# A change to a kernel

A Trainium2 kernel in Tile for eight cores. Each change is traced through the code before it is run; then its result is given, and at the end why.

## The inputs

From the reference program:

~~~python
kernel_name = 'mk_adaln_d1_jaxref_r4_bf691c'
~~~

The reference program's inputs, by name, type and shape, before any split over the cores:

~~~text
L0_attn_x: bfloat16 [8, 1024, 256]
L0_attn_ln_w: bfloat16 [256]
L0_attn_ln_b: bfloat16 [256]
L0_attn_in_proj_w: bfloat16 [256, 1312]
L0_attn_conv_w: bfloat16 [768, 4]
L0_attn_conv_b: bfloat16 [768]
L0_attn_dt_bias: bfloat16 [32]
L0_attn_A_log: bfloat16 [32]
L0_attn_D_skip: bfloat16 [32]
L0_attn_rms_w: bfloat16 [512]
L0_attn_out_proj_w: bfloat16 [512, 256]
L0_attn_mlp_w1: bfloat16 [256, 1024]
L0_attn_mlp_b1: bfloat16 [1024]
L0_attn_mlp_w2: bfloat16 [1024, 256]
L0_attn_mlp_b2: bfloat16 [256]
L0_ffn_w1_w: bfloat16 [1024, 256]
L0_ffn_w1_s: bfloat16 [1024]
L0_ffn_w2_w: bfloat16 [1024, 256]
L0_ffn_w2_s: bfloat16 [1024]
L0_ffn_h1_w: bfloat16 [1024, 1024]
L0_ffn_h1_s: bfloat16 [1024]
L0_ffn_h2_w: bfloat16 [1024, 1024]
L0_ffn_h2_s: bfloat16 [1024]
L0_ffn_w3_w: bfloat16 [256, 1024]
L0_ffn_w3_s: bfloat16 [256]
L0_c: bfloat16 [8, 256]
L0_wmod: bfloat16 [256, 1536]
~~~

## The kernel

This version passes the check below.

~~~python
import numpy as np
import ml_dtypes
from concourse import mybir
BF = mybir.dt.bfloat16
F32 = mybir.dt.float32
ACT = mybir.ActivationFunctionType
OP = mybir.AluOpType
G8 = [list(range(8))]
ALL = ("core_a", "core_b", "hbm")
BLK = (1, 2, 2, 2, 1)
NB = len(BLK)
TI = tuple(sum(BLK[:b]) for b in range(NB))
def input_shard_spec():
    return {
        "L0_attn_x": (ALL, None, None),
        "L0_c": (ALL, None),
        "L0_ffn_w1_w": (ALL, None),
        "L0_ffn_w2_w": (ALL, None),
        "L0_ffn_h1_w": (ALL, None),
        "L0_ffn_h2_w": (ALL, None),
        "L0_ffn_w3_w": (ALL, None),
    }
def _consts():
    k = np.arange(128)
    kk, ii = k[:, None], k[None, :]
    half = (kk // 64) == (ii // 64)
    ident = kk == ii
    tri64 = (kk <= ii) & half
    after = kk > ii
    ones = np.ones((128, 128), bool)
    first = np.broadcast_to(kk < 64, (128, 128))
    after1 = (kk > ii) & (kk < 64)
    ind = np.repeat(kk % 8 == np.arange(8)[None, :], 128, axis=1)
    gm = (kk % 64) <= np.arange(64)[None, :]
    c16 = np.concatenate([np.asarray(a, np.float32) for a in
                          (ident, tri64, after, ones, first, after1, ind, gm)], axis=1)
    s = (k // 8) % 4
    negb = -(s % 2).astype(np.float32)
    mv = (s < 2).astype(np.float32)
    c32 = np.stack([negb, mv, 1 - mv, mv - 1, mv], axis=1).astype(np.float32)
    return c16.astype(ml_dtypes.bfloat16), c32
def kernel(tc, ins, outs):
    nc = tc.nc
    out = outs[0]
    x_d = ins["L0_attn_x"]
    cst = tc.alloc_tile_pool(name="cst", bufs=1)
    wk = tc.alloc_tile_pool(name="wk", bufs=2)
    wk1 = tc.alloc_tile_pool(name="wk1", bufs=1)
    pd = tc.alloc_tile_pool(name="pd", bufs=2, space=_psum())
    pf = tc.alloc_tile_pool(name="pf", bufs=3, space=_psum())
    ps = tc.alloc_tile_pool(name="ps", bufs=3, space=_psum())
    def T(shape, dt, name, tag=None):
        return cst.tile(shape, dt, name=name, tag=tag or name)
    def bc(ap, axis, n):
        a = ap.unsqueeze(axis)
        shp = list(a.shape)
        shp[axis] = n
        return a.to_broadcast(shp)
    xs = T([128, 8, 256], BF, "xs")
    xv = x_d[0].rearrange("(i p) d -> p i d", p=128)
    nc.sync.dma_start(xs[:, 0:1, :], xv[:, 0:1, :])
    crow = T([128, 2], BF, "crow")
    nc.scalar.dma_start(crow[:], ins["L0_c"][:, :].rearrange("o (k p) -> p (o k)", p=128))
    wmod = T([128, 2, 1536], BF, "wmod", "x1")
    wmv = ins["L0_wmod"][:, :].rearrange("(k p) n -> p k n", p=128)
    nc.sync.dma_start(wmod[:, :, 0:512], wmv[:, :, 0:512])
    c16n, c32n = _consts()
    c16_d = nc.inline_tensor(c16n, name="c16_const")
    c32_d = nc.inline_tensor(c32n, name="c32_const")
    c16 = T([128, 1856], BF, "c16")
    c32 = T([128, 5], F32, "c32")
    nc.scalar.dma_start(c16[:, 0:768], c16_d[:, 0:768])
    ident = c16[:, 0:128]
    tri64, after, ones, first, after1 = (c16[:, 128 * j:128 * j + 128] for j in range(1, 6))
    ind = c16[:, 768:1792].rearrange("p (h i) -> p h i", h=8)
    gm = c16[:, 1792:1856]
    R_LW, R_LB, R_CB, R_RMS, R_B1, R_S1, R_S2, R_H1, R_H2, R_S3, R_B2 = 0, 2, 4, 10, 14, 22, 30, 38, 46, 54, 56
    nrow = 58
    rows = T([64, 128], BF, "rows")
    def rowload(eng, key, r0, n):
        eng.dma_start(rows[r0:r0 + n, :], ins[key][:].rearrange("(r c) -> r c", c=128))
    def rowb(key, n, name, eng):
        t = T([128, n], BF, name)
        eng.dma_start(t[:], ins[key][:].unsqueeze(0).to_broadcast([128, n]))
        return t
    w_in = T([128, 2, 1312], BF, "w_in")
    w_iv = ins["L0_attn_in_proj_w"][:, :].rearrange("(k p) n -> p k n", p=128)
    nc.sync.dma_start(w_in[:, :, 512:1312], w_iv[:, :, 512:1312])
    rowload(nc.gpsimd, "L0_attn_ln_w", R_LW, 2)
    rowload(nc.gpsimd, "L0_attn_ln_b", R_LB, 2)
    rowload(nc.gpsimd, "L0_attn_conv_b", R_CB, 6)
    dtb = rowb("L0_attn_dt_bias", 32, "dtb", nc.gpsimd)
    alog = rowb("L0_attn_A_log", 32, "alog", nc.gpsimd)
    cwr = T([6, 128, 4], BF, "cwr")
    nc.sync.dma_start(cwr[:], ins["L0_attn_conv_w"][:, :].rearrange("(r c) k -> r c k", c=128))
    nat = T([128, 2, 1024], BF, "nat", "x2")
    nat1 = wk1.tile([128, 2, 256], BF, name="nat1", tag="g2")
    nat3 = wk1.tile([32, 1024], BF, name="nat3", tag="hg")
    nc.sync.dma_start(nat1[:, 0, :], ins["L0_ffn_w1_w"][:, :])
    nc.sync.dma_start(nat1[:, 1, :], ins["L0_ffn_w2_w"][:, :])
    nc.sync.dma_start(nat[:, 0, :], ins["L0_ffn_h1_w"][:, :])
    nc.sync.dma_start(nat[:, 1, :], ins["L0_ffn_h2_w"][:, :])
    nc.sync.dma_start(nat3[:], ins["L0_ffn_w3_w"][:, :])
    nc.sync.dma_start(xs[:, 1:3, :], xv[:, 1:3, :])
    nc.sync.dma_start(c16[:, 768:1856], c16_d[:, 768:1856])
    nc.sync.dma_start(c32[:], c32_d[:, :])
    nc.sync.dma_start(w_in[:, :, 0:512], w_iv[:, :, 0:512])
    dsk = T([4, 8], BF, "dsk")
    nc.sync.dma_start(dsk[:], ins["L0_attn_D_skip"][:].rearrange("(r c) -> r c", c=8))
    rowload(nc.sync, "L0_attn_rms_w", R_RMS, 4)
    for key, r0 in (("L0_attn_mlp_b1", R_B1), ("L0_ffn_w1_s", R_S1),
                    ("L0_ffn_w2_s", R_S2), ("L0_ffn_h1_s", R_H1), ("L0_ffn_h2_s", R_H2)):
        rowload(nc.sync, key, r0, 8)
    rowload(nc.sync, "L0_ffn_w3_s", R_S3, 2)
    rowload(nc.sync, "L0_attn_mlp_b2", R_B2, 2)
    nc.sync.dma_start(wmod[:, :, 512:1536], wmv[:, :, 512:1536])
    wo = T([128, 4, 256], BF, "wo")
    nc.sync.dma_start(wo[:], ins["L0_attn_out_proj_w"][:, :].rearrange("(k p) n -> p k n", p=128))
    m1 = T([128, 2, 1024], BF, "m1")
    nc.sync.dma_start(m1[:], ins["L0_attn_mlp_w1"][:, :].rearrange("(k p) n -> p k n", p=128))
    m2 = T([128, 8, 256], BF, "m2")
    nc.sync.dma_start(m2[:], ins["L0_attn_mlp_w2"][:, :].rearrange("(k p) n -> p k n", p=128))
    nc.sync.dma_start(xs[:, 3:8, :], xv[:, 3:8, :])
    cols = T([128, 64], F32, "cols")
    kcol = T([128, 32], F32, "kcol")
    modb = T([128, 3, 256], BF, "modb")
    gw = T([128, 256], F32, "gw")
    gab2 = T([128, 256], BF, "gab2")
    mcol = T([128, 8], F32, "mcol")
    hres = T([128, 8, 256], BF, "hres")
    xn1 = T([128, 8, 256], BF, "xn1")
    XT = T([128, 2, 1024], BF, "XT")
    dtv = T([128, 8, 32], F32, "dtv")
    dah = T([128, 8, 4, 4, 8], BF, "dah")
    dal = T([128, 8, 4, 4, 8], BF, "dal")
    S = T([128, 512], BF, "S")
    dD = T([128, 4, 128], BF, "dD")
    dC = T([128, 6, 4, 128], BF, "dC")
    Ar = T([128, 32], F32, "Ar")
    cT = T([128, 2], BF, "cT")
    cB = T([128, 2, 128], BF, "cB")
    xpad = []
    for i in range(2):
        t = T([128, 16, 96], BF, f"xpad{i}")
        nc.vector.memset(t[:], 0.0)
        xpad.append(t)
    nh = T([128, 2], F32, "nh")
    nc.vector.memset(nh[:], -0.5)
    def rstd_of(mv, n, name):
        r = wk.tile([128, 2], F32, name=name + "r")
        v = wk.tile([128, 2], F32, name=name + "v")
        nc.gpsimd.tensor_scalar(v[:, 0:n], mv, 1e-5, None, op0=OP.add)
        nc.gpsimd.tensor_tensor(r[:, 0:n], v[:, 0:n], nh[:, 0:n], op=OP.pow)
        return r
    def ln_stats(src, n, name):
        st = wk.tile([128, 2, 6], F32, name=name + "st")
        mv = wk.tile([128, 2, 2], F32, name=name + "mv")
        for i in range(n):
            nc.vector.bn_stats(st[:, i, :], src[:, i, :])
            nc.vector.bn_aggr(mv[:, i, :], st[:, i, :])
        return mv, rstd_of(mv[:, 0:n, 1], n, name)
    def ln_apply(dst, src, n, stats):
        mv, r = stats
        for i in range(n):
            nc.vector.tensor_scalar(dst[:, i, :], src[:, i, :], mv[:, i, 0:1], r[:, i:i + 1],
                                    op0=OP.subtract, op1=OP.mult)
    def layernorm(dst, src, n, name):
        ln_apply(dst, src, n, ln_stats(src, n, name))
    def to_channels(dst, src, n, scale, bias, act=False):
        for k in range(2):
            tp = ps.tile([128, 2, 128], BF, name="tp", tag="sm")
            for i in range(n):
                nc.tensor.transpose(tp[:, i, :], src[:, i, 128 * k:128 * k + 128], ident)
            tv = tp[:, 0:n, :].rearrange("p a b -> p (a b)")
            if act:
                nc.scalar.activation(dst(k), tv, ACT.Identity, scale=scale(k), bias=bias(k))
            else:
                nc.vector.tensor_scalar(dst(k), tv, scale(k), bias(k), op0=OP.mult, op1=OP.add)
    def tap(m, k):
        return kcol[:, 8 + 6 * k + m:9 + 6 * k + m]
    def lnw(k):
        return cols[:, R_LW + k:R_LW + k + 1]
    def lnb(k):
        return cols[:, R_LB + k:R_LB + k + 1]
    def mod_rows(j):
        mp = pf.tile([128, 2, 256], F32, name="mp", tag="ff")
        for kt in range(2):
            nc.tensor.matmul(mp[:].rearrange("p a b -> p (a b)"), lhsT=cB[:, kt, :],
                             rhs=wmod[:, kt, 512 * j:512 * j + 512], start=kt == 0, stop=kt == 1)
        return mp
    def prep0():
        nc.scalar.activation(cT[:], crow[:], ACT.Silu)
        nc.vector.tensor_copy(cB[:], bc(cT[:], 2, 128))
        return mod_rows(0)
    def prep1():
        rps = ps.tile([128, 64], BF, name="rps", tag="sm")
        nc.tensor.transpose(rps[:, 0:10], rows[0:10, :], ident[0:10, 0:10])
        nc.vector.tensor_copy(cols[:, 0:10], rps[:, 0:10])
        kps = ps.tile([128, 64], BF, name="kps", tag="sm")
        for k in range(4):
            nc.tensor.transpose(kps[:, 8 + 6 * k:14 + 6 * k], cwr[:, :, k], ident[0:6, 0:6])
        nc.vector.tensor_copy(kcol[:, 8:32], kps[:, 8:32])
    def taps(ms, put):
        for m in ms:
            for k in range(4):
                put(dC[:, m, k, :], ident, tap(m, k))
    def on_act(o, i, sc):
        nc.scalar.activation(o, i, ACT.Copy, scale=sc)
    def on_dve(o, i, sc):
        nc.vector.tensor_scalar(o, i, sc, None, op0=OP.mult)
    def on_pool(o, i, sc):
        nc.gpsimd.tensor_scalar(o, i, sc, None, op0=OP.mult)
    def prep2():
        rps = ps.tile([128, 64], BF, name="rps", tag="sm")
        nc.tensor.transpose(rps[:, 0:nrow], rows[0:nrow, :], ident[0:nrow, 0:nrow])
        nc.scalar.copy(cols[:, 10:nrow], rps[:, 10:nrow])
        dsk16 = T([4, 8, 16], BF, "dsk16")
        nc.gpsimd.tensor_copy(dsk16[:], bc(dsk[:], 2, 16))
        kps = ps.tile([128, 64], BF, name="kps", tag="sm")
        nc.tensor.transpose(kps[:, 0:4], dsk16[:].rearrange("p a b -> p (a b)"), ident[0:4, 0:4])
        nc.scalar.copy(kcol[:, 0:4], kps[:, 0:4])
        for t in range(4):
            on_act(dD[:, t, :], ident, kcol[:, t:t + 1])
    def prep3():
        mc = ps.tile([128, 4, 2], F32, name="mc", tag="sm")
        for j in range(8):
            for kt in range(2):
                nc.tensor.matmul(mc[:, j // 2, j % 2:j % 2 + 1], lhsT=wmod[:, kt, 512 + 128 * j:640 + 128 * j],
                                 rhs=cT[:, kt:kt + 1], start=kt == 0, stop=kt == 1)
        ms4 = T([128, 4, 2], F32, "ms4")
        nc.vector.tensor_copy(ms4[:], mc[:])
        nc.vector.tensor_copy(mcol[:, 0:4:2], ms4[:, 1, :])
        nc.vector.tensor_scalar(mcol[:, 4:8:2], ms4[:, 2, :], 1.0, None, op0=OP.add)
        ga, gb = ms4[:, 0:4:3, :], T([128, 2, 2], F32, "gates")
        mg = T([128, 2, 2], F32, "mg")
        nc.vector.tensor_scalar(mg[:], ga, -1.0, 0.25, op0=OP.mult, op1=OP.max)
        nc.vector.tensor_tensor(mg[:], mg[:], ga, op=OP.max)
        sg = T([128, 2, 2], F32, "sg")
        nc.vector.tensor_scalar(sg[:], ga, 0.0, 2.0, op0=OP.is_ge, op1=OP.mult)
        nc.vector.scalar_tensor_tensor(gb[:], sg[:], -1.0, mg[:], op0=OP.add, op1=OP.mult)
        gv = T([128, 4, 2], F32, "gv")
        gh = T([128, 2], BF, "gh")
        nc.vector.tensor_copy(gv[:, 0, :], gb[:, 0, :])
        nc.vector.tensor_tensor(gv[:, 1, :], gb[:, 0, :], cols[:, R_B2:R_B2 + 2], op=OP.mult)
        nc.vector.tensor_tensor(gv[:, 2, :], gb[:, 1, :], cols[:, R_S3:R_S3 + 2], op=OP.mult)
        nc.vector.tensor_copy(gh[:], gv[:, 2, :])
        nc.vector.tensor_tensor(gv[:, 3, :], gv[:, 2, :], gh[:], op=OP.subtract)
        yield
        dg = wk1.tile([128, 4, 2, 128], BF, name="dg", tag="a")
        for v in range(4):
            for k in range(2):
                on_act(dg[:, v, k, :], ident, gv[:, v, k:k + 1])
        br = pf.tile([128, 2, 256], F32, name="br", tag="ff")
        bw = pf.tile([128, 256], F32, name="bw", tag="ff")
        for v in range(2):
            nc.tensor.matmul(br[:, v, :], lhsT=ones, rhs=dg[:, v, :, :].rearrange("p a b -> p (a b)"), start=True, stop=True)
        for v in range(2, 4):
            nc.tensor.matmul(bw[:], lhsT=ones, rhs=dg[:, v, :, :].rearrange("p a b -> p (a b)"), start=v == 2, stop=v == 3)
        nc.scalar.copy(modb[:, 2, :], br[:, 0, :])
        nc.scalar.copy(gab2[:], br[:, 1, :])
        nc.scalar.copy(gw[:], bw[:])
        yield
    mineA = wk1.tile([128, 2, 2, 128], BF, name="mineA", tag="a")
    mineB = T([128, 2, 8, 128], BF, "mineB", "x3")
    mineC = T([128, 8, 32], BF, "mineC")
    gA = T([128, 8, 512], BF, "gA")
    gB1 = T([128, 8, 1024], BF, "gB1")
    gB2 = T([128, 8, 1024], BF, "gB2")
    gC = T([128, 8, 256], BF, "gC")
    def gather(*pairs):
        with tc.collective(replica_groups=G8, shared_outs=[d[:] for d, _ in pairs], sems=len(pairs)) as cc:
            for (dst, src), recv in zip(pairs, cc.sems):
                cc.remote_dma_broadcast_einops(dst[:], src, remote_sem=recv, repeat="R p f -> S p R f")
            for (dst, src), recv in zip(pairs, cc.sems):
                cc.wait_inc(recv, 16, acquire=[dst[:]])
    def weights():
        ta = pf.tile([128, 4, 128], BF, name="ta", tag="ff")
        for w in range(2):
            for k in range(2):
                nc.tensor.transpose(ta[:, 2 * w + k, :], nat1[:, w, 128 * k:128 * k + 128], ident)
        nc.scalar.copy(mineA[:].rearrange("p a b c -> p (a b) c"), ta[:])
        yield
        for w in range(2):
            tb = pf.tile([128, 8, 128], BF, name="tb", tag="ff")
            for k in range(8):
                nc.tensor.transpose(tb[:, k, :], nat[:, w, 128 * k:128 * k + 128], ident)
            nc.scalar.copy(mineB[:, w, :, :], tb[:])
            yield
        tcp = pf.tile([128, 8, 32], BF, name="tcp", tag="ff")
        for k in range(8):
            nc.tensor.transpose(tcp[:, k, :], nat3[:, 128 * k:128 * k + 128], ident[0:32, 0:32])
        nc.scalar.copy(mineC[:], tcp[:])
        gather((gA, mineA[:].rearrange("p a b c -> p (a b c)")),
               (gB1, mineB[:, 0, :, :].rearrange("p b c -> p (b c)")),
               (gB2, mineB[:, 1, :, :].rearrange("p b c -> p (b c)")),
               (gC, mineC[:].rearrange("p b c -> p (b c)")))
    def A1(mt, kt):
        return gA[:, mt, 128 * kt:128 * kt + 128]
    def A2(mt, kt):
        return gA[:, mt, 256 + 128 * kt:256 + 128 * kt + 128]
    w3r = gC[:].rearrange("p r (k o) -> p k r o", k=8)
    EX = [dict() for _ in range(NB)]
    def norms(b):
        n, i0 = BLK[b], TI[b]
        hn = wk.tile([128, 2, 256], BF, name="hn")
        st = ln_stats(xs[:, i0:i0 + n, :], n, "la")
        yield
        ln_apply(hn, xs[:, i0:i0 + n, :], n, st)
        mp = EX[b].pop("mp", None)
        if mp is not None:
            nc.vector.scalar_tensor_tensor(hn[:, 0, :], mp[:, 1, :], 1.0, hn[:, 0, :], op0=OP.add, op1=OP.mult)
            nc.vector.tensor_tensor(hres[:, 0, :], hn[:, 0, :], mp[:, 0, :], op=OP.add)
        else:
            nc.vector.tensor_tensor(hn[:, 0:n], hn[:, 0:n], bc(modb[:, 1, :], 1, n), op=OP.mult)
            nc.vector.tensor_tensor(hres[:, i0:i0 + n, :], hn[:, 0:n], bc(modb[:, 0, :], 1, n), op=OP.add)
        hm = wk.tile([128, 2, 256], BF, name="hm")
        st = ln_stats(hres[:, i0:i0 + n, :], n, "lb")
        yield
        ln_apply(hm, hres[:, i0:i0 + n, :], n, st)
        if 0 < b < 4:
            yield
        to_channels(lambda k: XT[:, k, 128 * i0:128 * (i0 + n)], hm, n, lnw, lnb, act=b in (2, 3))
        if 0 < b < 4:
            yield
        dps = ps.tile([128, 2, 32], F32, name="dps", tag="sm")
        for i in range(n):
            for k in range(2):
                nc.tensor.matmul(dps[:, i, :], lhsT=XT[:, k, 128 * (i0 + i):128 * (i0 + i) + 128],
                                 rhs=w_in[:, k, 1280:1312], start=k == 0, stop=k == 1)
        nc.vector.tensor_tensor(dtv[:, i0:i0 + n, :], dps[:, 0:n], bc(dtb[:], 1, n), op=OP.add)
        yield
    def softplus(i0, i1):
        nc.scalar.activation(dtv[:, i0:i1, :], dtv[:, i0:i1, :], ACT.Softplus)
    def decay(b):
        n, i0 = BLK[b], TI[b]
        i1 = i0 + n
        ve = nc.vector
        da = wk1.tile([128, 2, 32], F32, name="da")
        ve.tensor_tensor(da[:, 0:n], dtv[:, i0:i1, :], bc(Ar[:], 1, n), op=OP.mult)
        ve.tensor_scalar(da[:, 0:n], da[:, 0:n], -87.0, None, op0=OP.max)
        for i in range(n):
            dav = bc(da[:, i, :].rearrange("p (r q) -> p r q", q=8), 2, 4)
            ve.tensor_copy(dah[:, i0 + i], dav)
            ve.tensor_tensor(dal[:, i0 + i], dav, dah[:, i0 + i], op=OP.subtract)
    def pre(b):
        n, i0 = BLK[b], TI[b]
        cs = ps.tile([128, 2, 128], F32, name="cs", tag="sm")
        for i in range(n):
            nc.tensor.matmul(cs[:, i, :], lhsT=dah[:, i0 + i].rearrange("p r s q -> p (r s q)"), rhs=tri64,
                             start=True, stop=False)
            nc.tensor.matmul(cs[:, i, :], lhsT=dal[:, i0 + i].rearrange("p r s q -> p (r s q)"), rhs=tri64,
                             start=False, stop=True)
        chi = wk1.tile([128, 2, 128], BF, name="chi")
        nc.vector.tensor_copy(chi[:, 0:n], cs[:, 0:n])
        W = wk1.tile([128, 2, 128], BF, name="W")
        nc.vector.scalar_tensor_tensor(W[:, 0:n], chi[:, 0:n], c32[:, 0:1], cs[:, 0:n], op0=OP.mult, op1=OP.add)
        LT = wk.tile([128, 2, 128], BF, name="LT")
        nc.vector.tensor_scalar(LT[:, 0:n], W[:, 0:n], c32[:, 3:4], c32[:, 4:5], op0=OP.mult, op1=OP.add)
        V = wk1.tile([128, 2, 128], BF, name="V")
        nc.vector.tensor_scalar(V[:, 0:n], W[:, 0:n], c32[:, 1:2], c32[:, 2:3], op0=OP.mult, op1=OP.add)
        Rr = []
        for i in range(n):
            R = wk.tile([128, 8, 128], BF, name="Rr")
            nc.vector.tensor_tensor(R[:], bc(V[:, i, :], 1, 8), ind, op=OP.mult)
            Rr.append(R)
        EX[b].update(LT=LT, Rr=Rr)
    def exps(b):
        n, i0 = BLK[b], TI[b]
        e = EX[b]
        LT = e["LT"]
        cu = ps.tile([128, 2, 5, 32], F32, name="cu", tag="sm")
        for j, lw in enumerate((tri64, after, ones, first, after1)):
            for src, st in ((dah, True), (dal, False)):
                nc.tensor.matmul(cu[:, 0:n, j, :].rearrange("p n (r q) -> p n r q", q=8), lhsT=lw,
                                 rhs=src[:, i0:i0 + n, :, 0, :], start=st, stop=not st)
        ed = wk.tile([128, 2, 5, 32], F32, name="ed")
        nc.scalar.activation(ed[:, 0:n].rearrange("p n a b -> p (n a b)"),
                             cu[:, 0:n].rearrange("p n a b -> p (n a b)"), ACT.Exp)
        e["ed"] = ed
        e["MT"] = [[] for _ in range(n)]
        yield
        for i in range(n):
            for r in range(0, 4, 2):
                MT = wk.tile([128, 16, 64], BF, name="MT", bufs=4)
                df = [pd.tile([128, 512], F32, name=f"df{rr}", tag="diff") for rr in range(2)]
                for rr in range(2):
                    q0 = 32 * (r + rr)
                    for jh in range(2):
                        nc.tensor.matmul(
                            df[rr][64 * jh:64 * jh + 64, :], lhsT=LT[q0:q0 + 32, i, 64 * jh:64 * jh + 64],
                            rhs=e["Rr"][i][q0:q0 + 32, :, 64 * jh:64 * jh + 64],
                            start=True, stop=True, tile_position=(q0, 64 * jh))
                for rr in range(2):
                    nc.scalar.activation(MT[:, 8 * rr:8 * rr + 8, :].rearrange("p h i -> p (h i)"), df[rr][:], ACT.Exp)
                e["MT"][i].append(MT)
                yield
    def inproj(b):
        n, i0 = BLK[b], TI[b]
        tb = 128 * n
        xpre = wk.tile([128, 6, 4 + 256], BF, name="xpre")
        if b == 0:
            nc.vector.memset(xpre[:, :, 0:4], 0.0)
        else:
            pt = 128 * BLK[b - 1]
            nc.gpsimd.tensor_copy(xpre[:, :, 0:4], EX[b - 1]["xpre"][:, :, pt:pt + 4])
        EX[b]["xpre"] = xpre
        for m in (4, 0, 2):
            mmp = pf.tile([128, 2, 256], F32, name="mmp", tag="ff")
            for j in range(2):
                for k in range(2):
                    nc.tensor.matmul(mmp[:, j, 0:tb], lhsT=w_in[:, k, 512 + 128 * (m + j):640 + 128 * (m + j)],
                                     rhs=XT[:, k, 128 * i0:128 * i0 + tb], start=k == 0, stop=k == 1)
            nc.scalar.copy(xpre[:, m:m + 2, 4:4 + tb], mmp[:, :, 0:tb])
            yield
    def conv(b):
        n, i0 = BLK[b], TI[b]
        tb = 128 * n
        e = EX[b]
        xpre = e["xpre"]
        xc = wk.tile([128, 6, 256], BF, name="xc")
        zs = wk.tile([128, 4, 256], BF, name="zs")
        e["xc"], e["zs"] = xc, zs
        for m in (4, 0, 2):
            cp = pd.tile([128, 2, 256], F32, name="cp", tag="diff")
            for j in range(2):
                for k in range(4):
                    nc.tensor.matmul(cp[:, j, 0:tb], lhsT=dC[:, m + j, k, :], rhs=xpre[:, m + j, 1 + k:1 + k + tb],
                                     start=k == 0, stop=k == 3)
            for j in range(2):
                nc.scalar.activation(xc[:, m + j, 0:tb], cp[:, j, 0:tb], ACT.Silu,
                                     bias=cols[:, R_CB + m + j:R_CB + m + j + 1])
            yield
        for m in range(0, 4, 2):
            mmp = pd.tile([128, 2, 256], F32, name="cp", tag="diff")
            for j in range(2):
                for k in range(2):
                    nc.tensor.matmul(mmp[:, j, 0:tb], lhsT=w_in[:, k, 128 * (m + j):128 + 128 * (m + j)],
                                     rhs=XT[:, k, 128 * i0:128 * i0 + tb], start=k == 0, stop=k == 1)
            nc.scalar.activation(zs[:, m:m + 2, 0:tb], mmp[:, :, 0:tb], ACT.Silu)
            yield
    def scan_a(b, i):
        e = EX[b]
        xc = e["xc"]
        if True:
            c = TI[b] + i
            t0 = 128 * i
            hs = [slice(t0, t0 + 64), slice(t0 + 64, t0 + 128)]
            xp = ps.tile([128, 5, 128], BF, name="xp", tag="sm")
            for t in range(4):
                nc.tensor.transpose(xp[:, t, :], xc[:, t, t0:t0 + 128], ident)
            nc.tensor.transpose(xp[:, 4, :], xc[:, 4, t0:t0 + 128], ident)
            xq = xpad[c % 2]
            xqw = xq[:].rearrange("p h (a e) -> p h a e", a=2)[:, :, :, 0:16]
            nc.vector.tensor_tensor(xqw, xp[:, 0:4, :].rearrange("p t (h a e) -> p (t h) a e", a=2, e=16),
                                    bc(dtv[:, c, :].rearrange("p (h a) -> p h a", a=2), 3, 16), op=OP.mult)
            Bt = wk.tile([128, 128], BF, name="Bt")
            nc.vector.tensor_copy(Bt[:], xp[:, 4, :])
            gp = ps.tile([128, 128], F32, name="gp", tag="sm")
            for jh in range(2):
                nc.tensor.matmul(gp[64 * jh:64 * jh + 64, 0:64], lhsT=xc[:, 4, hs[jh]], rhs=xc[:, 5, hs[jh]],
                                 start=True, stop=True, tile_position=(0, 64 * jh), skip_group_check=True)
            nc.tensor.matmul(gp[0:64, 64:128], lhsT=xc[:, 4, hs[0]], rhs=xc[:, 5, hs[1]],
                             start=True, stop=True, tile_position=(0, 0), skip_group_check=True)
            GT = wk.tile([128, 64], BF, name="GT")
            nc.vector.tensor_tensor(GT[:], gp[:, 0:64], gm, op=OP.mult)
            GO = wk.tile([64, 64], BF, name="GO")
            nc.vector.tensor_copy(GO[:], gp[0:64, 64:128])
            e["ch", i] = dict(xq=xq, xqw=xqw, Bt=Bt, GT=GT, GO=GO)
    def scan_x(b, i):
        e = EX[b]
        ed = e["ed"]
        h = e["ch", i]
        xqw = h["xqw"]
        if True:
            c = TI[b] + i
            def edh(j, p=128):
                return bc(ed[0:p, i, j, :].rearrange("p (h a) -> p h a", a=2), 3, 16)
            xd = None
            if c < 7:
                xd = wk.tile([128, 16, 2, 16], BF, name="xd")
                nc.gpsimd.tensor_tensor(xd[:], xqw, edh(1), op=OP.mult)
            xv = wk.tile([64, 16, 2, 16], BF, name="xv")
            nc.gpsimd.tensor_tensor(xv[:], xqw[0:64], edh(4, 64), op=OP.mult)
            h.update(xd=xd, xv=xv)
    def scan_s(b, i):
        e = EX[b]
        ed = e["ed"]
        if True:
            c = TI[b] + i
            S1 = Sd = None
            if c > 0:
                S1 = wk.tile([128, 512], BF, name="S1")
                nc.gpsimd.tensor_tensor(S1[:].rearrange("p (h e) -> p h e", e=16),
                                        S[:].rearrange("p (h e) -> p h e", e=16), bc(ed[:, i, 3, :], 2, 16), op=OP.mult)
            if 0 < c < 7:
                Sd = wk.tile([128, 32, 16], F32, name="Sd", bufs=1)
                nc.gpsimd.tensor_tensor(Sd[:], S[:].rearrange("p (h e) -> p h e", e=16),
                                        bc(ed[:, i, 2, :], 2, 16), op=OP.mult)
            e["st", i] = (S1, Sd)
    def scan_m(b, i):
        GT = EX[b]["ch", i]["GT"]
        for MT in EX[b]["MT"][i]:
            nc.vector.tensor_scalar(MT[:], MT[:], 1.0, None, op0=OP.min)
        for MT in EX[b]["MT"][i]:
            nc.vector.tensor_tensor(MT[:], MT[:], bc(GT[:], 1, 16), op=OP.mult)
    def scan_b(b, i):
        e = EX[b]
        xc, ed = e["xc"], e["ed"]
        h = e["ch", i]
        S1, Sd = e["st", i]
        xd, xv, Bt, GO = h["xd"], h["xv"], h["Bt"], h["GO"]
        if True:
            c = TI[b] + i
            t0 = 128 * i
            hs = [slice(t0, t0 + 64), slice(t0 + 64, t0 + 128)]
            yop = ps.tile([128, 512], F32, name="yop", tag="sm")
            lo_p = 0 if c > 0 else 64
            if c > 0:
                nc.tensor.matmul(yop[0:64, :], lhsT=xc[:, 5, hs[0]], rhs=S[:], start=True, stop=True,
                                 tile_position=(0, 0))
                nc.tensor.matmul(yop[64:128, :], lhsT=xc[:, 5, hs[1]], rhs=S1[:], start=True, stop=False,
                                 tile_position=(0, 64))
            nc.tensor.matmul(yop[64:128, :], lhsT=GO[:], rhs=xv[:].rearrange("p h a e -> p (h a e)"),
                             start=c == 0, stop=True, tile_position=(0, 64))
            yo = wk.tile([128, 32, 16], BF, name="yo")
            if c == 0:
                nc.gpsimd.memset(yo[0:64], 0.0)
            nc.vector.tensor_tensor(yo[lo_p:128], yop[lo_p:128].rearrange("p (h e) -> p h e", e=16),
                                    bc(ed[lo_p:128, i, 0, :], 2, 16), op=OP.mult)
            if c < 7:
                sp = ps.tile([128, 512], F32, name="sp", tag="sm")
                nc.tensor.matmul(sp[:], lhsT=Bt[:], rhs=xd[:].rearrange("p h a e -> p (h a e)"), start=True, stop=True)
                if c == 0:
                    nc.vector.tensor_copy(S[:], sp[:])
                else:
                    nc.vector.tensor_tensor(S[:], Sd[:].rearrange("p h e -> p (h e)"), sp[:], op=OP.add)
            h["yo"] = yo
    def gated_a(b, i):
        e = EX[b]
        xc, zs = e["xc"], e["zs"]
        if True:
            t0 = 128 * i
            h = e["ch", i]
            xq, MTs, yo = h["xq"], e["MT"][i], h["yo"]
            yps = [ps.tile([128, 4, 64], F32, name=f"yp{jh}", tag="sm") for jh in range(2)]
            for t in range(4):
                for par in range(2):
                    for s in range(4):
                        pr = 4 * t + s
                        hd = 2 * pr + par
                        for jh in range(2):
                            q0 = 64 * jh
                            nc.tensor.matmul(yps[jh][32 * s:32 * s + 32, t, :],
                                             lhsT=xq[q0:q0 + 64, pr, 32 * par:32 * par + 32],
                                             rhs=MTs[hd // 16][q0:q0 + 64, hd % 16, :],
                                             start=(t == 0 and par == 0), stop=False,
                                             skip_group_check=True, tile_position=(q0, 32 * s))
            yg = wk.tile([128, 4, 128], BF, name="yg")
            for jh in range(2):
                sl = slice(t0 + 64 * jh, t0 + 64 * jh + 64)
                for t in range(4):
                    nc.tensor.matmul(yps[jh][:, t, :], lhsT=dD[:, t, :], rhs=xc[:, t, sl], start=False,
                                     stop=False, skip_group_check=True)
                for t in range(4):
                    nc.tensor.matmul(yps[jh][:, t, :], lhsT=yo[:, 8 * t:8 * t + 8, :].rearrange("p h e -> p (h e)"),
                                     rhs=ident[:, 64 * jh:64 * jh + 64], start=False, stop=t == 3,
                                     skip_group_check=True)
                nc.vector.tensor_tensor(yg[:, :, 64 * jh:64 * jh + 64], yps[jh][:], zs[:, :, sl], op=OP.mult)
            y2 = wk.tile([128, 4, 128], BF, name="y2")
            nc.gpsimd.tensor_tensor(y2[:], yg[:], yg[:], op=OP.mult)
            h["yg"], h["y2"] = yg, y2
    def gated_b(b, i):
        e = EX[b]
        h = e["ch", i]
        yg, y2 = h["yg"], h["y2"]
        if i == 0:
            e["o2"] = wk.tile([128, 2, 256], BF, name="o2")
        o2 = e["o2"]
        if True:
            c = TI[b] + i
            op_ = ps.tile([128, 257], F32, name="op_", tag="sm")
            for t in range(4):
                nc.tensor.matmul(op_[:, 0:256], lhsT=yg[:, t, :], rhs=wo[:, t, :], start=t == 0, stop=t == 3)
            for t in range(4):
                nc.tensor.matmul(op_[:, 256:257], lhsT=y2[:, t, :], rhs=ones[:, 0:1], start=t == 0, stop=t == 3)
            ms = wk.tile([128, 1], F32, name="ms")
            nc.vector.tensor_scalar(ms[:], op_[:, 256:257], 1.0 / 512, None, op0=OP.mult)
            rs = rstd_of(ms[:], 1, "rs")
            nc.vector.scalar_tensor_tensor(o2[:, i, :], op_[:, 0:256], rs[:, 0:1], hres[:, c, :],
                                           op0=OP.mult, op1=OP.add)
    def norm2(b):
        n, i0 = BLK[b], TI[b]
        e = EX[b]
        h2 = wk.tile([128, 2, 256], BF, name="h2", tag="hn")
        layernorm(h2, e["o2"], n, "lc")
        e["h2"] = h2
    def tr2(b):
        n = BLK[b]
        i0 = TI[b]
        h2T = wk.tile([128, 2, 256], BF, name="h2T")
        to_channels(lambda k: h2T[:, k, 0:128 * n], EX[b]["h2"], n, lnw, lnb, act=b == 0)
        EX[b]["h2T"] = h2T
    def mlp1(b):
        tb = 128 * BLK[b]
        e = EX[b]
        h2T = e["h2T"]
        a = wk1.tile([128, 8, 256], BF, name="a")
        e["a"] = a
        for m in range(0, 8, 2):
            if b > 1 and m % 4 == 0:
                mmp = pd.tile([128, 2, 256], F32, name="cp", tag="diff")
            else:
                mmp = pf.tile([128, 2, 256], F32, name="mmp", tag="ff")
            for j in range(2):
                for k in range(2):
                    nc.tensor.matmul(mmp[:, j, 0:tb], lhsT=m1[:, k, 128 * (m + j):128 + 128 * (m + j)],
                                     rhs=h2T[:, k, 0:tb], start=k == 0, stop=k == 1)
            for j in range(2):
                nc.scalar.activation(a[:, m + j, 0:tb], mmp[:, j, 0:tb], ACT.Relu,
                                     bias=cols[:, R_B1 + m + j:R_B1 + m + j + 1])
            yield
    def base(b):
        n, i0 = BLK[b], TI[b]
        EX[b]["xb"] = xb = wk.tile([128, 2, 256], BF, name="xb")
        nc.gpsimd.tensor_tensor(xb[:, 0:n], xs[:, i0:i0 + n, :], bc(gab2[:], 1, n), op=OP.add)
    def mlp2(b):
        n, i0 = BLK[b], TI[b]
        e = EX[b]
        o2, a = e["o2"], e["a"]
        xb = e["xb"]
        for i in range(n):
            c = i0 + i
            mo = pf.tile([128, 256], F32, name="mo", tag="ff")
            for k in range(8):
                nc.tensor.matmul(mo[:], lhsT=a[:, k, 128 * i:128 * i + 128], rhs=m2[:, k, :],
                                 start=k == 0, stop=k == 7)
            at = wk.tile([128, 256], BF, name="at")
            nc.vector.tensor_tensor(at[:], mo[:], o2[:, i, :], op=OP.add)
            nc.vector.tensor_tensor(at[:], at[:], modb[:, 2, :], op=OP.mult)
            nc.vector.tensor_tensor(xn1[:, c, :], at[:], xb[:, i, :], op=OP.add)
            yield
        h3 = wk.tile([128, 2, 256], BF, name="h3", tag="hm")
        st = ln_stats(xn1[:, i0:i0 + n, :], n, "ld")
        yield
        ln_apply(h3, xn1[:, i0:i0 + n, :], n, st)
        e["h3"] = h3
    def tr3(b):
        n = BLK[b]
        h3T = wk.tile([128, 2, 256], BF, name="h3T")
        to_channels(lambda k: h3T[:, k, 0:128 * n], EX[b]["h3"], n, lambda k: mcol[:, 4 + 2 * k:5 + 2 * k],
                    lambda k: mcol[:, 2 * k:2 * k + 1])
        EX[b]["h3T"] = h3T
    def ffn1(b):
        tb = 128 * BLK[b]
        h3T = EX[b]["h3T"]
        hg = wk1.tile([128, 8, 256], BF, name="hg")
        EX[b]["hg"] = hg
        for m in range(8):
            uv = pf.tile([128, 2, 256], F32, name="mmp", tag="ff")
            for k in range(2):
                nc.tensor.matmul(uv[:, 0, 0:tb], lhsT=A1(m, k), rhs=h3T[:, k, 0:tb], start=k == 0, stop=k == 1)
            for k in range(2):
                nc.tensor.matmul(uv[:, 1, 0:tb], lhsT=A2(m, k), rhs=h3T[:, k, 0:tb], start=k == 0, stop=k == 1)
            su = wk.tile([128, 256], BF, name="su")
            nc.scalar.activation(su[:, 0:tb], uv[:, 0, 0:tb], ACT.Silu, scale=cols[:, R_S1 + m:R_S1 + m + 1])
            nc.vector.scalar_tensor_tensor(hg[:, m, 0:tb], uv[:, 1, 0:tb], cols[:, R_S2 + m:R_S2 + m + 1],
                                           su[:, 0:tb], op0=OP.mult, op1=OP.mult)
            if m % 2:
                yield
    hold, held = [], []
    def release():
        hold.pop()
        for g in held:
            g()
        held.clear()
    def ffnh(b, src, w, R_, name):
        tb = 128 * BLK[b]
        src = EX[b][src]
        dst = (T([128, 8, 256], BF, name, "x1") if name == "g1" else
               wk1.tile([128, 8, 256], BF, name=name))
        EX[b][name] = dst
        for m in range(0, 8, 2):
            hp = pf.tile([128, 2, 256], F32, name="mmp", tag="ff")
            for j in range(2):
                for k in range(8):
                    nc.tensor.matmul(hp[:, j, 0:tb], lhsT=w[:, m + j, 128 * k:128 * k + 128], rhs=src[:, k, 0:tb],
                                     start=k == 0, stop=k == 7)
            def gelus(m=m, hp=hp):
                for j in range(2):
                    nc.scalar.activation(dst[:, m + j, 0:tb], hp[:, j, 0:tb], ACT.Gelu,
                                         scale=cols[:, R_ + m + j:R_ + m + j + 1])
            if hold:
                held.append(gelus)
            else:
                gelus()
            yield
    def ffn3(b):
        n, i0 = BLK[b], TI[b]
        g2 = EX[b]["g2"]
        ov = out[:, :, :].rearrange("r (i p) d -> p r i d", p=128)
        parts = 2 if b == NB - 1 else 1
        w = 256 // parts
        wps = []
        for i in range(n):
            for h in range(parts):
                wp = pf.tile([128, 256], F32, name="mo", tag="ff")
                for k in range(8):
                    nc.tensor.matmul(wp[:, 0:w], lhsT=g2[:, k, 128 * i:128 * i + 128],
                                     rhs=w3r[:, k, 8 // parts * h:8 // parts * (h + 1)], start=k == 0, stop=k == 7)
                wps.append((i, slice(w * h, w * h + w), wp))
            yield
        ots = [wk.tile([128, 256], F32, name="ot") for _ in range(n)]
        ofs = [wk.tile([128, 256], BF, name="of") for _ in range(n)]
        for i, o, wp in wps:
            nc.vector.tensor_tensor(ots[i][:, o], wp[:, 0:w], gw[:, o], op=OP.mult)
            nc.vector.tensor_tensor(ofs[i][:, o], ots[i][:, o], xn1[:, i0 + i, o], op=OP.add)
        ogs = [(T([128, 8, 256], BF, f"og{i0 + i}", "x2" if (i0 + i) % 2 == 0 else "x3"), ofs[i][:])
               for i in range(n)]
        gather(*ogs)
        for i, (og, _) in enumerate(ogs):
            nc.sync.dma_start(ov[:, :, i0 + i, :], og[:])
        yield
    def run(g):
        for _ in g:
            pass
    def chain(*gs):
        for g in gs:
            yield from g
    def take(g, k):
        for _ in range(k):
            if next(g, g) is g:
                return
    def mixer(b, nn, fh=iter(()), ex=None):
        n = BLK[b]
        scan_s(b, 0)
        scan_a(b, 0)
        scan_x(b, 0)
        yield
        if n > 1:
            scan_a(b, 1)
            scan_x(b, 1)
            yield
        scan_b(b, 0)
        if n > 1:
            scan_s(b, 1)
        yield
        gated_a(b, 0)
        take(nn, 1)
        yield
        if n > 1:
            scan_m(b, 1)
            scan_b(b, 1)
        gated_b(b, 0)
        yield
        if n > 1:
            gated_a(b, 1)
            take(nn, 1)
            yield
        if ex is not None:
            hold.append(1)
            take(ex, 2)
            take(fh, 1)
        if n > 1:
            gated_b(b, 1)
        norm2(b)
        if ex is not None:
            take(ex, 1)
            take(fh, 1)
            run(ex)
            release()
            take(fh, 1)
        else:
            yield
            yield
        tr2(b)
        yield
        run(mlp1(b))
        run(nn)
        yield
        base(b)
        if b == 0:
            yield from mlp2(b)
        else:
            run(mlp2(b))
    def interleave(*gs):
        gs = list(gs)
        while gs:
            for g in list(gs):
                if next(g, g) is g:
                    gs.remove(g)
                else:
                    yield
    def prologue():
        n0, n1, n2, w, p3 = norms(0), norms(1), norms(2), weights(), prep3()
        m = mixer(0, iter(()))
        take(n0, 1)
        EX[0]["mp"] = mp = prep0()
        take(n0, 1)
        prep1()
        taps((4, 5), on_dve)
        nc.scalar.activation(Ar[:], alog[:], ACT.Exp)
        taps((0, 1), on_act)
        run(n0)
        nc.vector.tensor_scalar(Ar[:], Ar[:], -1.0, None, op0=OP.mult)
        taps((2, 3), on_pool)
        nc.vector.tensor_scalar(modb[:, 1, :], mp[:, 1, :], 1.0, None, op0=OP.add)
        nc.vector.tensor_copy(modb[:, 0, :], mp[:, 0, :])
        softplus(0, 1)
        decay(0)
        take(n1, 1)
        run(inproj(0))
        pre(0)
        run(conv(0))
        take(n1, 1)
        e0 = exps(0)
        take(e0, 1)
        take(m, 1)
        run(e0)
        take(n1, 2)
        prep2()
        scan_m(0, 0)
        run(n1)
        for t in range(4):
            on_pool(wo[:, t, :], wo[:, t, :], cols[:, R_RMS + t:R_RMS + t + 1])
        softplus(1, 1 + BLK[1])
        take(m, 1)
        decay(1)
        pre(1)
        e1, ip = exps(1), inproj(1)
        take(e1, 1)
        run(w)
        take(e1, 1)
        take(m, 1)
        take(e1, 1)
        take(ip, 1)
        take(e1, 1)
        take(p3, 1)
        take(ip, 1)
        take(m, 1)
        take(e1, 1)
        take(ip, 1)
        run(e1)
        cv = conv(1)
        f1 = ffn1(0)
        fh = chain(ffnh(0, "hg", gB1, R_H1, "g1"), ffnh(0, "g1", gB2, R_H2, "g2"))
        n3, ex = norms(3), exps(2)
        take(cv, 2)
        scan_s(1, 0)
        take(m, 1)
        take(n2, 1)
        take(cv, 1)
        take(m, 2)
        scan_a(1, 0)
        scan_x(1, 0)
        run(p3)
        take(m, 1)
        scan_a(1, 1)
        scan_x(1, 1)
        scan_m(1, 0)
        scan_b(1, 0)
        scan_s(1, 1)
        take(n2, 1)
        take(m, 2)
        take(n2, 1)
        run(m)
        take(n2, 1)
        tr3(0)
        run(cv)
        run(n2)
        take(f1, 1)
        scan_m(1, 1)
        gated_a(1, 0)
        take(f1, 1)
        scan_b(1, 1)
        take(f1, 1)
        gated_b(1, 0)
        gated_a(1, 1)
        run(f1)
        softplus(TI[2], TI[3])
        decay(2)
        take(fh, 1)
        gated_b(1, 1)
        take(fh, 1)
        norm2(1)
        take(n3, 1)
        take(fh, 3)
        tr2(1)
        take(fh, 1)
        run(mlp1(1))
        take(n3, 1)
        run(fh)
        base(1)
        pre(2)
        run(mlp2(1))
        ip, f3 = inproj(2), ffn3(0)
        take(ex, 2)
        take(ip, 1)
        take(ex, 1)
        take(ip, 1)
        take(ex, 1)
        take(f3, 1)
        run(ex)
        tr3(1)
        run(ip)
        run(f3)
        EX[3]["nn"] = n3
    Eng = mybir.EngineType
    with tc.manual_schedule(engines={Eng.Activation, Eng.PE, Eng.DVE, Eng.Pool}):
        prologue()
        for b in range(1, NB):
            f3 = ffn3(b - 1) if b > 1 else iter(())
            last = b + 1 == NB
            f1 = ffn1(b)
            fh = chain(ffnh(b, "hg", gB1, R_H1, "g1"), ffnh(b, "g1", gB2, R_H2, "g2"))
            if 1 < b and b + 2 < NB:
                softplus(TI[b + 2], TI[b + 2] + BLK[b + 2])
            cv = conv(b + 1) if not last else iter(())
            if last:
                take(f3, 1)
                tr3(b)
                run(f3)
            elif b > 1:
                ip = inproj(b + 1)
                take(ip, 2)
                take(f3, 1)
                run(ip)
                take(f3, 1)
                take(cv, 1)
                tr3(b)
                run(f3)
                take(cv, 1)
            else:
                take(EX[3]["nn"], 1)
                take(cv, 2)
            if last:
                run(f1)
                run(fh)
                break
            ex = exps(b + 2) if b + 2 < NB else None
            m = mixer(b + 1, norms(b + 3) if b + 3 < NB else iter(()), fh, ex)
            take(f1, 1)
            take(cv, 1)
            if b == 1:
                take(EX[3]["nn"], 1)
            elif ex is not None:
                decay(b + 2)
            take(f1, 1)
            if b == 1:
                run(EX[3]["nn"])
            elif ex is not None:
                pre(b + 2)
            take(m, 1)
            take(cv, 1)
            take(f1, 1)
            if BLK[b + 1] > 1:
                take(m, 1)
            run(cv)
            scan_m(b + 1, 0)
            run(f1)
            if b == 1:
                softplus(TI[3], TI[4])
            for j, _ in enumerate(m):
                take(fh, 1)
                if b == 1 and j == 1:
                    decay(3)
                if b == 1 and j == 2:
                    pre(3)
            run(fh)
        run(ffn3(NB - 1))
    for p in (ps, pf, pd, wk1, wk, cst):
        p.release()
def _psum():
    import concourse.bass as bass
    return bass.MemoryType.PSUM
~~~

## The check

Each version is built for the chip and then run in the instruction-level simulator with its race detector on. The run must end, and the outputs must be finite and agree with the reference within bounds. A version can fail by a data race, a semaphore race, a deadlock, NaN or inf, wrong values, a read of memory that it has not written, or a refusal by the build. The simulator fills memory that was never written with NaN and refuses most reads of bytes that still belong to an earlier tile. Tile gives a tile its slot at its first write; tiles of one tag take their slots in the order in which the code first writes them, while other ready work may be reordered; a deadlock over slots is found when the kernel is built. The race detector takes semaphore waits and drains, with what follows from them, as order. Queue order serves between TensorE's matmuls and transposes, except in the row-tile case below; on another engine it does not order a compute instruction's write after an earlier compute instruction's read, whatever the distance. It also counts as data races, when nothing orders them, two engines on one PSUM bank and 32-partition quadrant, reads included; two matmuls from different row tiles of one tiling mode into one bank and quadrant; and two Pool instructions in which different Q7 cores both read or both write the same 16 partitions, the cores being counted from each operand's start partition. A wait on an engine's compute instruction covers its earlier compute instructions. Most reads of SBUF or PSUM bytes last written under another tensor's name are refused, padding included.

## Change 1, to the kernel above

~~~diff
--- before.py
+++ after.py
@@ -852,22 +852,23 @@
         take(m, 2)
         scan_a(1, 0)
         scan_x(1, 0)
-        run(p3)
-        take(m, 1)
         scan_a(1, 1)
         scan_x(1, 1)
+        take(n2, 1)
+        take(m, 1)
+        take(cv, 1)
         scan_m(1, 0)
+        run(p3)
+        take(m, 2)
         scan_b(1, 0)
         scan_s(1, 1)
-        take(n2, 1)
-        take(m, 2)
-        take(n2, 1)
         run(m)
         take(n2, 1)
+        run(cv)
         tr3(0)
-        run(cv)
+        take(n2, 1)
+        take(f1, 1)
         run(n2)
-        take(f1, 1)
         scan_m(1, 1)
         gated_a(1, 0)
         take(f1, 1)
~~~

### Trace

1. The diff is one hunk inside `prologue()`, taken in its order.
 - `run(p3)` and `take(m, 1)` leave the place after `scan_x(1, 0)`. They touch `dg`, `br`, `bw`, `modb`, `gab2`, `gw`, and one stage of `mixer(0)`.
 - `take(n2, 1)`, `take(m, 1)`, `take(cv, 1)` are added after `scan_x(1, 1)`. They touch tags `hn`, `ff`, `diff` and whatever tile that mixer stage writes.
 - `run(p3)` and `take(m, 2)` now stand between `scan_m(1, 0)` and `scan_b(1, 0)`.
 - The former `take(n2, 1)`, `take(m, 2)`, `take(n2, 1)` are removed.
 - `run(cv)` moves before `tr3(0)`; one `take(n2, 1)` and `take(f1, 1)` now precede `run(n2)`.

2. Which stage of `m` does each take run? `mixer(0, ...)` has n = 1. Its stages are: 1 scan_s/a/x, 2 `scan_b`, 3 `gated_a`, 4 `gated_b`, 5 `norm2`, 6 empty, 7 `tr2`, 8 `run(mlp1(b))`, 9 `base` and the first part of `mlp2`, 10 stats, 11 `ln_apply`. Four takes precede `cv = conv(1)`. Then `take(m, 1)` is stage 5 and `take(m, 2)` is stages 6 and 7. The moved `take(m, 1)` is therefore stage 8, mlp1. The next `take(m, 2)` is stages 9 and 10, and `run(m)` is stage 11.

3. Does stage 9 read `modb[:, 2, :]` and `gab2` before they are written? Their writers are `nc.scalar.copy(modb[:, 2, :], br[:, 0, :])` and `nc.scalar.copy(gab2[:], br[:, 1, :])`, in the last part of p3. `run(p3)` still precedes the `take(m, 2)` that runs stages 9 and 10, so the data are written first in code order. That question closes.

4. What now lies between stage 8 and stage 9? The order was p3, mlp1, mlp2; it is now mlp1, p3, mlp2. mlp1 writes `a = wk1.tile([128, 8, 256], BF, name="a")`. p3 writes `dg = wk1.tile([128, 4, 2, 128], BF, name="dg", tag="a")`. The pool is `wk1`, `bufs=1`, so both use the single slot of tag "a". `mineA` holds it earlier and is last read by the gather in `run(w)`, so it is gone by then.

5. Does `a` release the slot before `dg` needs it? `a` is written by the eight Relu activations of mlp1 on ScalarE. Its readers are in mlp2: `nc.tensor.matmul(mo[:], lhsT=a[:, k, 128 * i:128 * i + 128], rhs=m2[:, k, :], ...)`, k = 0..7 with i = 0. Those belong to stage 9, after `run(p3)`. A tile's release depends on all its accessors, so `a` keeps the slot until the k = 7 matmul is done.

6. Could the `mo` matmuls run before p3's work? The prologue runs under `tc.manual_schedule(engines={Activation, PE, DVE, Pool})`, which names PE and ScalarE. On PE the code order is mlp1's matmuls, then p3's `br` and `bw` matmuls with `rhs=dg[...]`, then the `mo` matmuls. The Trainium skill's page on TensorE states that matmuls start and complete in program order. So `mo` stands behind `br`, `br` needs `dg`, the `on_act(dg[...])` writes need the slot, and the slot needs `mo`. That is a closed cycle.

7. Is there an escape by first-write order? Tiles of one tag are first written in code order: `a`, then `dg`. There is one slot, and `dg` cannot overtake `a`. In the old order `dg` came first and its readers, br and bw, preceded mlp1, so no cycle existed.

8. Remaining moves, briefly. `scan_a(1, 1)` uses c = 2 and writes `xpad[0]`, whose last reader is `gated_a(0, 0)` in stage 3, already issued. Its third `Bt` and `GT` follow the readers of chunk 0. `hm` of norms(2) and `h3` of block 0 share two slots, and `h3` is read by `tr3(0)` before norms(2)'s transposes. `conv(1)` has five yields; its fourth is taken early and the fifth by `run(cv)`, whose outputs `zs` are read only by the later `gated_a(1, 0)`. `ffn1(0)`'s first take follows `tr3(0)`, so `h3T` exists.

9. Weighing: the data flow holds, and the other moves show no fault. The slot cycle of steps 4 to 7 does not depend on timing. The forecast is a deadlock over the one slot of tag "a" in `wk1`, found when the kernel is built, between `dg` and mlp1's `a`.

Verdict before the run: it deadlocks (chance of passing: 3 in 100).

### Result

The version deadlocked.

~~~text
concourse.bass_interp.DeadlockException: Deadlock detected!
Tile dg_921 (needed by I-922, InstActivation from kernel.py::208) is waiting for a slot of tag 'a' of pool 'wk1' (bufs=1); all of that tag's slots are held by a_882.
If the tiles on a line above must be live at the same time, raise bufs= for their tag or give some of them another tag.
Core 0, ins I-923, InstActivation from kernel.py::208 deadlocked waiting for instruction I-922, InstActivation from kernel.py::208 to start in instruction I-923
Core 0, ins I-924, InstActivation from kernel.py::208 deadlocked waiting for instruction I-923, InstActivation from kernel.py::208 to start in instruction I-924
Core 0, ins I-932, InstMatmult from kernel.py::256 deadlocked waiting for instruction I-923, InstActivation from kernel.py::208 to complete in instruction I-932
Core 0, ins I-932, InstMatmult from kernel.py::256 deadlocked waiting for instruction I-922, InstActivation from kernel.py::208 to complete in instruction I-932
Core 0, ins I-933, InstMatmult from kernel.py::256 deadlocked waiting for instruction I-925, InstActi
~~~

## Trying a fix

Steps 4 to 6 found this fault: dg_921, first written by I-922, wants the slot of tag 'a' that a_882 holds, and matmul I-932 waits on I-922. The repair must place run(p3) before the take of mixer stage 8, so dg's readers precede a.

~~~diff
--- before.py
+++ after.py
@@ -856,8 +856,8 @@
         scan_x(1, 1)
         take(n2, 1)
+        run(p3)
         take(m, 1)
         take(cv, 1)
         scan_m(1, 0)
-        run(p3)
         take(m, 2)
         scan_b(1, 0)
~~~

The br and bw matmuls now precede mlp1's first write of a, so dg frees the one slot in time, and modb and gab2 are still written before stage 9. No tile or space is added. The rotations of hm, ff, diff and sm keep every earlier reader ahead of the next write. A fault in the moved norms or conv stages, hidden by the build failure, is the remaining risk, and it looks small. Chance of passing: 92 in 100.

The patched version passed the check.

The run confirms that with `run(p3)` ahead of stage 8 the version builds and passes; it was not run on a chip. The patch cures the fault. It gives up p3's move behind `mlp1(0)`, while p3 still follows `scan_x(1, 1)`. "The repair must place run(p3) before the take" is too strong: a tag of its own for `dg` would also part the two tiles, if its 2048 bytes per partition fit.

## Why change 1 failed

The deciding rule has two halves. Tile frees a slot only after all accessors of its tile, and `manual_schedule` keeps PE in code order, so where the tag has one slot, a last reader on PE that is issued behind work on the next tile can never free the slot. Before the change `dg` came first: its readers, the `br` and `bw` matmuls, stood ahead of `mlp1(0)`, so the slot was free when `a` needed it.

On a chip. The build stops while the instructions are being ordered, so no program exists and nothing reaches a chip.

The trace in hindsight. The forecast was right and reached the true cause. Step 2's stage count and steps 4 to 6 decided the case, and they hold. One clause of step 8 is false: `zs` of `conv(1)` is read by `gated_a(1, 1)` as well as by `gated_a(1, 0)`; both are issued after `run(cv)`, so nothing turns on it. The message settles that `a` held the slot while `dg` waited for it. The patched version returns `run(p3)` to a place before `mlp1(0)` and keeps the other moves, so its pass bears out step 8's finding that they bring no fault, as far as the simulator goes.

To carry over. When a stage is moved past another in a manually scheduled kernel, list the tags both write and count their slots. If no slot of a tag is left for the later tile, and the last reader of every tile that holds one must wait, through its own engine's order or through other engines, for work that needs the later tile, no slot can ever be freed.
